# A change to a kernel

A Trainium2 kernel in raw Bass. Each change is traced through the code before it is run; then its result is given, and at the end why.

## The inputs

From the reference program:

~~~python
kernel_name = 'mk_conv_preact_d4_conv_nchw256_r4_035449'
~~~

The reference program's inputs, by name, type and shape:

~~~text
x: float32 [16, 64, 16, 16]
L0_conv_conv_w: float32 [68, 64]
L0_conv_conv_b: float32 [68]
L0_conv_fw3: float32 [64, 1, 3, 3]
L0_conv_fw5: float32 [64, 1, 5, 5]
L0_conv_fw7: float32 [64, 1, 7, 7]
L0_conv_key_w: float32 [1, 64]
L0_conv_key_b: float32 [1]
L0_conv_v1_w: float32 [4, 64]
L0_conv_v1_b: float32 [4]
L0_conv_ln_w: float32 [4]
L0_conv_ln_b: float32 [4]
L0_conv_v2_w: float32 [64, 4]
L0_conv_v2_b: float32 [64]
L1_conv_dw_w: float32 [64, 1, 3, 3]
L1_conv_dw_b: float32 [64]
L1_conv_om_w: float32 [216, 64]
L1_conv_om_b: float32 [216]
L1_conv_vp_w: float32 [64, 64]
L1_conv_vp_b: float32 [64]
L1_conv_op_w: float32 [64, 64]
L3_conv_alpha: float32 [64, 1, 1]
L3_conv_weight: float32 [64, 64, 3, 3]
~~~

## The kernel

This version passes the check below. Parts that the changes do not touch are left out, as marked.

~~~python
from contextlib import ExitStack
import concourse.bass as bass
from concourse import mybir
F32 = mybir.dt.float32
F16 = mybir.dt.float16
BF16 = mybir.dt.bfloat16
I32 = mybir.dt.int32
ALU = mybir.AluOpType
ACT = mybir.ActivationFunctionType
AX = mybir.AxisListType
B, C, HW, PX = 16, 64, 16, 256
P = 128
FULL = B * C * PX // P
NQ, N4 = 4, 4
G, C4, C2 = 8, 4, 2
TAPS = 9
MAPS = 27
NODE_BLOCKS = 32
REACH = 16
ARENA = 34816
SPLIT = 256.0
GN_EPS = 1e-5
SX_V1, SX_V2B, SX_DWB, SX_KEY, SX_N = 0, 32, 40, 48, 56
def bass_preact_convs(nc, x, toep3, toep5, toep7, toepd, pw0, pw1, pw2, bias_n, small_x, key_b,
                      row_n, v2_w, alpha, sign_w, out):
    scratch_hat = nc.dram_tensor("scratch_hat", (B * C * PX,), F32, kind="Internal").ap()
    scratch_x2 = nc.dram_tensor("scratch_x2", (B * C * PX,), F32, kind="Internal").ap()
    scratch_x3 = nc.dram_tensor("scratch_x3", (B * C * PX,), F32, kind="Internal").ap()
    ctx = ExitStack()
    with ctx:
        def sb(name, cols, dt=F32):
            return ctx.enter_context(nc.sbuf_tensor(name, [P, cols], dt))[:, :]
        def view(t, col, dims, p0=0, n=P):
            row = t.ap[0][0]
            return bass.AP(t.tensor, t.offset + p0 * row + col, [[row, n]] + [list(d) for d in dims])
        def dram(t, off, dims):
            return bass.AP(t.tensor, t.offset + off, [list(d) for d in dims])
        sems = {}
        def sem(name):
            if name not in sems:
                sems[name] = ctx.enter_context(nc.semaphore(name))
            return sems[name]
        xs = sb("xs", FULL)
        ident = sb("ident", P)
        fold4 = sb("fold4", N4)
        fold16 = sb("fold16", HW)
        mean256 = sb("mean256", P)
# ... lines 48 to 54 left out
        adj = sb("adj", 3 * P)
        adj16 = sb("adj16", 6 * P, F16)
        adj_last = sb("adj_last", 2 * P, F16)
        ident16 = sb("ident16", P, F16)
        identS = sb("identS", P, F16)
        raw0, raw1, raw2 = sb("raw0", 192), sb("raw1", 640), sb("raw2", 128)
        k1 = sb("k1", 2560)
# ... lines 62 to 74 left out
        arena = sb("arena", ARENA)
        def cut(lo, n):
            assert lo + n <= ARENA
            return arena[:, lo:lo + n]
# ... lines 79 to 86 left out
        SLOT = PX + HW
# ... lines 88 to 102 left out
        omX = cut(0, 32 * PX)
        vsh = [cut(8192 + b * 2560, 2560) for b in range(5)]
        hx = cut(20992, 3 * TAPS * PX)
        hy = cut(27904, 3 * TAPS * PX)
        xh1, xX, dwX = cut(20992, FULL), cut(23040, FULL), cut(25088, FULL)
        turns = sb("turns", 3 * FULL)
        dN = turns[:, 0:FULL]
        omN = [turns[:, FULL:2 * FULL], turns[:, 2 * FULL:3 * FULL]]
        ring = [turns[:, c * 1024:(c + 1) * 1024] for c in range(6)] + [cut(4608 + c * 1024, 1024) for c in range(3)]
        RING, PRODUCTS = len(ring), 48
        A = sb("A", 3 * PX)
        fold0 = turns[:, 3 * FULL - TAPS * PX:3 * FULL]
        fold = [cut(0, TAPS * PX), cut(TAPS * PX, TAPS * PX)]
        beyond = small.bitcast(BF16)
        oN = dN
        X64 = cut(0, 4096)
        XT, xx = cut(4096, 2048), cut(6144, 2048)
        sq = cut(8192, 2048)
        hm = cut(10240, 4096).bitcast(F16)
        wraw, wsgn = cut(12400, TAPS * P), cut(13600, 576).bitcast(BF16)
        HM = cut(14336, 2048).bitcast(F16)
        HH = cut(16384, 3072).bitcast(F16)
        MM = cut(19456, 3072).bitcast(F16)
        colacc = cut(22528, 48 * P)
        E = [cut(28672, 2048), cut(30720, 2048), cut(32768, 2048), cut(6144, 2048)]
        x2R = omN[0]
        xh2 = dN
        n2, rs = small[:, 0:32], small[:, 32:64]
        rowsum, row16, Ssum, dexp = small[:, 64:96], small[:, 96:128], small[:, 128:160], small[:, 160:192]
        rsS, simii = small[:, 192:224], small[:, 224:256]
        colsum = small[:, 300:332]
        o2, x3R = cut(0, 2048), cut(2048, 2048)
        x3N = cut(4096, 2048)
        sgn = cut(6144, 2048)
        apad = cut(8192, 1296).bitcast(BF16)
        yout = cut(10240, 2048)
        pstat = small[:, 256:272]
        pavg = small[:, 272:288]
        pvar = small[:, 288:296]
        ps = ctx.enter_context(nc.psum_tensor("ps", [P, 4096], F32))[:, :]
        def bank(b, n=512):
            return ps[:, b * 512:b * 512 + n]
        def turned(q, which):
            return bank((3 * q + which) % 8).bitcast(F16)
        free_turned = [[("HHMM", 1)], [("HM", 1)], [("HHMM", 2)], [("HHMM", 3)]]
        CONV_BANKS = 7
        pw_order = [(0, 0), (0, 1), (1, 0), (1, 1), (0, 2), (1, 2)]
        conv_order = [(l, i - l) for i in range(G + 2) for l in range(3) if 0 <= i - l < G]
        def ctx_sums(m):
            return sum(l > 0 for l, g in conv_order[:m + 1])
        def to_rows_in(t, nq):
            return view(t, nq * 512, [(HW, HW), (PX, C2), (1, HW)])
        def cols(t, base, slot, nq):
            return view(t, base + nq, [(HW, HW), (slot, 8), (NQ, N4)])
        W = TAPS * PX
        Vd = cut(8192, 4096)
        acc, term = cut(15872, FULL), cut(18432, FULL)
        hxS, hyS, prS = hx[:, 0:W], hy[:, 0:W], hy[:, W:2 * W]
        xprime, wrapped = sb("xprime", 1), sb("wrapped", 1)
        def slow_vector(dve):
            def settle():
                dve.drain()
# ... lines 165 to 215 left out
            dve.wait_ge(sem("slow_copied"), HW)
            dve.tensor_copy(ps[:, 0:FULL], acc).then_inc(sem("window_sum"), 1)
        def slow_tensor(pe):
            with pe.Fori(0, HW) as r:
                pe.wait_ge(sem("slow_used"), r + 1)
                for q in range(4):
                    ins = pe.matmul(bank(q), rot1, view(Vd, q * 4 * PX, [(2 * PX, 2), (1, PX)]), start=True, stop=True)
                ins.then_inc(sem("slow_turned"), 1)
            pe.wait_ge(sem("slow_turned"), HW)
        block = ctx.enter_context(nc.Block())
        def nat(t, c4):
            return dram(t, c4 * 512, [(2048, 8), (65536, 4), (16384, 4), (1, 512)])
        def quad(t, c4):
            return view(t, 0, [(512, 4), (1, 512)], 32 * c4, 32)
        def toeplitz(eng, wt, src, k, done):
            w = 8 * k
            for c8 in range(8):
                eng.dma_start(view(wt, c8 * 16 * w, [(1, 16 * w)], 16 * c8, 16),
                              dram(src, c8 * 256 * w, [(16 * w, 16), (1, 16 * w)])).then_inc(sem(done), 16)
        @block.sync
        def _(sp):
            for c4 in range(C4):
                sp.dma_start(quad(xs, c4), nat(x, c4)).then_inc(sem("x_in"), 16)
            sp.dma_start(sN, dram(bias_n, 0, [(13, 32), (0, 4), (1, 13)])).then_inc(sem("bias_in"), 16)
            sp.wait_ge(sem("wt3_zero"), 1)
            toeplitz(sp, wt3, toep3, 3, "wt3_in")
# ... lines 242 to 245 left out
            sp.wait_ge(sem("wtd_zero"), 1)
            toeplitz(sp, wtd, toepd, 3, "wtd_in")
            sp.dma_start(alphaT[:, :], dram(alpha, 0, [(0, 2), (1, 64)])).then_inc(sem("l3_in"), 16)
            for b in (0, 1, 3, 4):
                s = b - 2
                sp.wait_ge(sem("v0_ready"), 4)
                sp.wait_ge(sem("vsh_zero"), 5)
                lo, n = max(0, -s), P - abs(s)
                sp.dma_start(view(vsh[b], 0, [(1, 2560)], lo, n),
                             view(vsh[2], 0, [(1, 2560)], lo + s, n)).then_inc(sem("vsh_in"), 16)
            sp.wait_ge(sem("l3_in"), 16)
            sp.wait_ge(sem("x2_ready"), 4)
            for c4 in range(C4):
                sp.dma_start(nat(scratch_x2, c4), quad(xs, c4)).then_inc(sem("x2_out"), 16)
            sp.wait_ge(sem("x2_out"), 64)
            sp.wait_ge(sem("X64_in0"), 16)
            sp.wait_ge(sem("X64_in1"), 16)
            sp.dma_start(x2R, dram(scratch_x2, 0, [(64, P), (8192, 32), (1, 64)])).then_inc(sem("x2R_in"), 16)
            sp.wait_ge(sem("HHMM"), 4)
            for t in (HH, MM):
                sp.dma_start(t[:, 4096:6144], t[:, 0:2048]).then_inc(sem("wrap_in"), 16)
            sp.wait_ge(sem("wraw_zero"), 1)
            for b2 in range(2):
                sp.dma_start(view(wraw, b2 * 64, [(P, TAPS), (1, 64)], 64 * b2, 64),
                             dram(sign_w, 0, [(576, 64), (64, TAPS), (1, 64)])).then_inc(sem("l3_in"), 16)
            for h in (1, 0):
                sp.wait_ge(sem("x3_ready"), 2 - h)
                sp.dma_start(dram(scratch_x3, h * 131072, [(64, P), (8192, 16), (1, 64)]),
                             x3R[:, h * 1024:(h + 1) * 1024]).then_inc(sem(f"x3_out{h}"), 16)
            for i, q in enumerate((2, 3, 0, 1)):
                sp.wait_ge(sem("y_ready"), i + 1)
                sp.dma_start(dram(out, q * 65536, [(PX, P), (32768, 2), (1, PX)]),
                             view(yout, q * 512, [(PX, 2), (1, PX)])).then_inc(sem("y_out"), 16)
            sp.wait_ge(sem("y_out"), 64)
        @block.gpsimd
        def _(pool):
            done = [0]
            def link(ins):
                ins.then_inc(sem("pool_step"), 1)
                done[0] += 1
                pool.wait_ge(sem("pool_step"), done[0])
            def diagonal(t, col, dims, pattern, base, mult, fill):
                v = view(t, col, dims)
                link(pool.affine_select(out=v, in_=v, compare_op=ALU.not_equal, fill=fill, base=base,
                                        pattern=pattern, channel_multiplier=mult))
            link(pool.memset(ident, 0.0))
            v = ident
            pool.affine_select(out=v, in_=v, compare_op=ALU.not_equal, fill=1.0, base=0,
                               pattern=[[-1, P]], channel_multiplier=1).then_inc(sem("ident_ready"), 1)
# ... lines 295 to 298 left out
            for t, w, value in ((mean256, 16, 1.0 / 256), (pair_mean, 2, 0.5)):
# ... lines 300 to 303 left out
                last = pool.affine_select(out=v, in_=v, compare_op=ALU.is_ge, fill=0.0, base=w - 1,
                                          pattern=[[w, P // w], [0, w]], channel_multiplier=-1)
                last.then_inc(sem("means_ready"), 1)
                pool.wait_ge(sem("means_ready"), 1 if w == 16 else 2)
            pool.memset(wtd, 0.0).then_inc(sem("wtd_zero"), 1)
# ... lines 309 to 340 left out
            link(pool.memset(adj16[:, 4 * P:5 * P], 0.0))
            pool.tensor_copy(ident16, ident).then_inc(sem("graph_ready"), 1)
            pool.wait_ge(sem("x1_ready"), 8)
            for b in range(5):
# ... lines 345 to 360 left out
        def _(act):
            act.dma_start(raw0, dram(pw0, 0, [(192, 32), (0, 4), (1, 192)])).then_inc(sem("raw0_in"), 16)
            def load_table(func):
                act.activation(table_out, eps[:, :], func).then_inc(sem("table"), 1)
            act.wait_ge(sem("ones_ready"), 4)
            load_table(ACT.Sqrt)
            act.dma_start(sX, dram(small_x, 0, [(SX_N, 8), (0, 16), (1, SX_N)])).then_inc(sem("smallx_in"), 16)
            act.wait_ge(sem("keyb_zero"), 1)
            act.dma_start(keyb[0:64, :], dram(key_b, 0, [(0, 64), (1, 1)])).then_inc(sem("small_in"), 16)
            act.dma_start(rowN[0:16, :], dram(row_n, 0, [(0, 16), (1, 12)])).then_inc(sem("small_in"), 16)
            act.dma_start(v2raw[0:32, :], dram(v2_w, 0, [(8, 8), (64, 4), (1, 8)])).then_inc(sem("small_in"), 16)
            act.dma_start(raw1, dram(pw1, 0, [(640, 32), (0, 4), (1, 640)])).then_inc(sem("raw12_in"), 16)
            act.dma_start(raw2, dram(pw2, 0, [(128, 32), (0, 4), (1, 128)])).then_inc(sem("raw12_in"), 16)
            roots = [0]
            def root(dst, src, add_eps=True):
                roots[0] += 1
                act.wait_ge(sem("root_asked"), roots[0])
                act.activation(dst, src, ACT.Sqrt, bias=eps[0:dst.shape[0], :] if add_eps else 0.0).then_inc(sem("root_given"), 1)
            for h in range(2):
                root(rstd[:, 2 * h:2 * h + 2], view(mv, 4 * h + 1, [(2, 2)]))
# ... lines 381 to 398 left out
            def values(h):
                for s in range(2):
                    act.wait_ge(sem("value_done"), 2 * h + s + 1)
                    act.activation(view(omN[1], h * 1024 + s * PX, [(512, 2), (1, PX)]),
                                   view(bank(4 + 2 * s + h), 0, [(PX, 2), (1, PX)]),
                                   ACT.Identity, bias=sN[:, 11 + s:12 + s]).then_inc(sem("value_bias"), 1)
# ... lines 405 to 410 left out
            def evacuate(js, h):
                if js == 1:
                    act.wait_ge(sem("v0_ready"), 4)
                elif js > 1:
                    act.wait_ge(sem("maps_turned"), 4 * (js - 1))
                for s in range(2):
                    act.wait_ge(sem("maps_done"), 4 * js + 2 * h + s + 1)
                    act.activation(view(omN[js % 2], h * 1024 + s * PX, [(512, 2), (1, PX)]),
                                   view(bank(4 * (js % 2) + 2 * s + h), 0, [(PX, 2), (1, PX)]),
                                   ACT.Identity, bias=sN[:, 3 + 2 * js + s:4 + 2 * js + s]).then_inc(sem("maps_bias"), 1)
            W = TAPS * PX
            def sizes(dst, src, n, turned):
                act.wait_ge(sem("maps_turned"), turned)
                act.activation(dst[:, W:W + n], omX[:, src:src + n], ACT.Abs).then_inc(sem("sizes"), 1)
            def go_beyond(col, dst, n):
                act.wait_ge(sem("sizes"), col + 1)
                act.activation(beyond[:, 0:n], dst[:, W:W + n], ACT.Relu, bias=minus_one[:, :],
                               accum_out=over[:, col:col + 1]).then_inc(sem("over"), 1)
            def hats_x(ky, n, sides):
                act.wait_ge(sem("over"), 3 if ky == 0 else 4)
                for dx in range(3):
                    def taps(t, c):
                        return view(t, c + (3 * ky + dx) * PX, [(3 * PX, n), (1, PX)])
                    ins = act.activation(taps(hx, W), taps(hx, W), ACT.Identity, scale=nvalid[:, dx + 1:dx + 2],
                                         bias=valid[:, dx + 1:dx + 2])
                    if sides:
                        act.activation(taps(hx, 0), taps(omX, 2 * W), ACT.Relu, scale=nvalid[:, dx:dx + 1])
                        ins = act.activation(taps(hx, 2 * W), taps(omX, 2 * W), ACT.Relu, scale=valid[:, dx + 2:dx + 3])
                ins.then_inc(sem("hats_x"), 1)
# ... lines 440 to 443 left out
            evacuate(1, 1)
            go_beyond(0, hy, 8 * PX)
            evacuate(2, 0)
            sizes(hy[:, 8 * PX:], 8 * PX, PX, 8)
            go_beyond(1, hy[:, 8 * PX:], PX)
            evacuate(2, 1)
            evacuate(3, 0)
            sizes(hx, 2 * W, 6 * PX, 12)
            evacuate(3, 1)
            go_beyond(2, hx, 6 * PX)
            hats_x(0, 2, False)
            sizes(hx[:, 6 * PX:], 2 * W + 6 * PX, 3 * PX, 16)
            go_beyond(3, hx[:, 6 * PX:], 3 * PX)
            hats_x(2, 1, True)
            root(rstd[:, 0:4], view(mv, 1, [(2, 4)]))
            act.wait_ge(sem("xhat2"), 4)
            for c4 in range(C4):
                act.dma_start(nat(scratch_hat, c4), quad(xh2, c4)).then_inc(sem("hat_out"), 16)
            act.wait_ge(sem("hat_out"), 64)
            for h in range(2):
                act.dma_start(view(X64, h * 2048, [(1, 2048)], 0, 64),
                              dram(scratch_hat, h * 2048, [(4096, 64), (1, 2048)])).then_inc(sem(f"X64_in{h}"), 16)
            for q in range(4):
                act.wait_ge(sem("xt_done"), q + 1)
                act.activation(sq[:, q * 512:(q + 1) * 512], bank(q), ACT.Square).then_inc(sem("sq"), 1)
            for q in range(4):
                if q == 2:
                    root(rs, n2, add_eps=False)
                act.activation(XT[:, q * 512:(q + 1) * 512], bank(q), ACT.Copy).then_inc(sem("xt"), 1)
            for q in range(5):
                if q < 4:
                    act.wait_ge(sem("xx"), q + 1)
                    act.activation(view(hm, q * 2048, [(256, 8), (64, 2), (1, 64)]), view(xx, q * 512, [(64, 8), (0, 2), (1, 64)]),
                                   ACT.Copy).then_inc(sem("h_half"), 1)
                if q:
                    act.wait_ge(sem("m_half"), q)
                    act.activation(view(hm, q * 2048 - 1856, [(256, 8), (1, 64)]),
                                   view(hm, q * 2048 - 1920, [(256, 8), (1, 64)]), ACT.Copy).then_inc(sem("m_copy"), 1)
            for q in range(4):
                act.wait_ge(sem("turn_done"), 3 * q + 2)
                act.activation(HM[:, q * 1024:(q + 1) * 1024], turned(q, 1), ACT.Copy).then_inc(sem("HM"), 1)
            def span_exp(i, k):
                act.wait_ge(sem("span_done"), i + 1)
                act.activation(E[k], ps[:, (k % 2) * 2048:(k % 2 + 1) * 2048], ACT.Exp, scale=0.5 / SPLIT ** 2,
                               accum_out=rowsum[:, bass.ds(i, 1)]).then_inc(sem("exp_done"), 1)
            for i in range(4):
                span_exp(i, i)
            with act.Fori(1, NODE_BLOCKS // 4) as it:
                for k in range(4):
                    act.wait_ge(sem("col_near"), 4 * it + k - 2)
                    span_exp(4 * it + k, k)
            for t in range(2):
                act.wait_ge(sem("col_near"), NODE_BLOCKS - 2 + t)
                act.wait_ge(sem("far_done"), t + 1)
                for i in range(REACH):
                    c, row = i * P, REACH * (1 - t) + i
                    ins = act.activation(E[t][:, c:c + P], ps[:, t * 2048 + c:t * 2048 + c + P], ACT.Exp,
                                         scale=0.5 / SPLIT ** 2, accum_out=row16[:, row:row + 1])
                ins.then_inc(sem("exp_done"), 1)
                if t == 0:
                    act.wait_ge(sem("simii"), 1)
                    act.activation(dexp, simii, ACT.Exp, scale=0.5, bias=half[:, :]).then_inc(sem("dexp"), 1)
            act.wait_ge(sem("table"), 3)
            load_table(ACT.Sqrt)
            for h in (1, 0):
                act.wait_ge(sem(f"x3_out{h}"), 16)
                act.dma_start(view(x3N, h * 1024, [(PX, 4), (1, PX)]),
                              dram(scratch_x3, h * 131072, [(PX, P), (32768, 4), (1, PX)])).then_inc(sem(f"x3N_in{h}"), 16)
                root(rstd[:, 4 * h:4 * h + 4], pvar[:, 4 * h:4 * h + 4])
        @block.vector
        def _(dve):
            done = [0]
            def link(ins):
                ins.then_inc(sem("dve_step"), 1)
                done[0] += 1
                dve.wait_ge(sem("dve_step"), done[0])
            last, roots = [None], [0]
            def inverse_root(t, least=None, meanwhile=None):
                roots[0] += 1
                last[0].then_inc(sem("root_asked"), 1)
                if meanwhile is not None:
                    meanwhile()
                dve.wait_ge(sem("root_given"), roots[0])
                if least is not None:
                    link(dve.tensor_scalar(t, t, least, None, ALU.max))
                link(dve.reciprocal(t, t))
            def group_norm(dst, ready, before, first=0, n=NQ):
                images = range(first, first + n)
                for q in images:
                    before(q)
                    ins = dve.bn_stats(stats[:, 6 * q:6 * q + 6], xs[:, q * 512:(q + 1) * 512])
                link(ins)
                for q in images:
                    ins = dve.bn_aggr(mv[:, 2 * q:2 * q + 2], stats[:, 6 * q:6 * q + 6])
                last[0] = ins
                inverse_root(rstd[:, first:first + n])
                for q in images:
                    dve.tensor_scalar(dst[:, q * 512:(q + 1) * 512], xs[:, q * 512:(q + 1) * 512], mv[:, 2 * q:2 * q + 1],
                                      rstd[:, q:q + 1], ALU.subtract, ALU.mult).then_inc(sem(ready), 1)
# ... lines 543 to 548 left out
            dve.wait_ge(sem("ident_ready"), 1)
            dve.tensor_reduce(fold4, view(ident, 0, [(1, 4), (4, 32)]), AX.X, ALU.add).then_inc(sem("fold_ready"), 1)
            dve.tensor_reduce(fold16, view(ident, 0, [(1, 16), (16, 8)]), AX.X, ALU.add).then_inc(sem("fold_ready"), 1)
            dve.tensor_reduce(group_of[0:32, :], view(ident, 0, [(4, 8), (1, 4)], 0, 32), AX.X, ALU.add).then_inc(sem("fold_ready"), 1)
            dve.wait_ge(sem("fold_ready"), 3)
            dve.wait_ge(sem("raw0_in"), 16)
# ... lines 555 to 567 left out
            for h in range(2):
                dve.wait_ge(sem("l0_pw_bias"), 2 * h + 2)
                for nq in (2 * h, 2 * h + 1):
                    dve.transpose(cols(tX, 0, PX, nq), to_rows_in(tN, nq)).then_inc(sem("t_turned"), 1)
            dve.wait_ge(sem("l0_pw_bias"), 6)
            for nq in range(NQ):
                dve.transpose(cols(gX, 0, PX, nq), view(gN, nq * PX, [(HW, HW), (0, C2), (1, HW)])).then_inc(sem("g_turned"), 1)
            dve.wait_ge(sem("g_turned"), 4)
            dve.wait_ge(sem("t_turned"), 4)
            for m, (l, g) in enumerate(conv_order):
# ... lines 578 to 584 left out
                if l == 2:
                    dve.tensor_reduce(ctx_all[:, g * SLOT + PX:(g + 1) * SLOT], view(ctxs[2], g * PX, [(1, HW), (HW, HW)]),
                                      AX.X, ALU.add).then_inc(sem("rows3"), 1)
                link(dve.tensor_tensor(out=tmpg[:, 0:PX], in0=ctxs[l][:, sl], in1=gate, op=ALU.mult))
                dve.tensor_tensor(out=dst, in0=dst, in1=tmpg[:, 0:PX], op=ALU.add).then_inc(sem("ctx_summed"), 1)
                dve.wait_ge(sem("ctx_summed"), max(1, ctx_sums(m)))
            def global_gated(h):
                dve.wait_ge(sem("glob_done"), 1)
                link(dve.tensor_tensor(out=view(tmp, h * 1024, [(PX, 4), (HW, HW), (1, HW)]),
                                       in0=view(bank(0), h * 64, [(HW, 4), (0, HW), (1, HW)]),
                                       in1=view(gX, 3 * PX, [(0, 4), (HW, HW), (1, HW)]), op=ALU.mult))
            def global_added(h):
                link(dve.tensor_tensor(out=view(tmp, h * 1024, [(PX, 4), (1, PX)]),
                                       in0=view(ctx_all, 4 * h * SLOT, [(SLOT, 4), (1, PX)]),
                                       in1=view(tmp, h * 1024, [(PX, 4), (1, PX)]), op=ALU.add))
            def turned_back(nq):
                link(dve.transpose(to_rows_in(ctxs[0], nq), cols(tmp, 0, PX, nq)))
            dve.wait_ge(sem("kv_done"), 1)
# ... lines 603 to 607 left out
            link(dve.scalar_tensor_tensor(out=kS, in0=bank(7, PX), scalar=keyb[:, 0:1], in1=kC, op0=ALU.add, op1=ALU.add))
            dve.tensor_reduce(kmax[0:64, :], view(kS, 0, [(1, HW), (HW, HW)], 0, 64), AX.X, ALU.max).then_inc(sem("kmax"), 1)
            global_gated(0)
            dve.wait_ge(sem("kmax_turned"), 1)
            link(dve.tensor_reduce(gmax[0:16, :], view(bank(2), 0, [(1, 64)], 0, 16), AX.X, ALU.max))
            dve.tensor_scalar(diag[0:16, :], ident[0:16, 0:16], gmax[0:16, 0:1], None, ALU.mult).then_inc(sem("max_diag"), 1)
            global_gated(1)
            dve.wait_ge(sem("max_spread"), 1)
# ... lines 616 to 619 left out
            link(dve.tensor_tensor(out=kC[64:P, :], in0=kS[64:P, :], in1=kE[64:P, :], op=ALU.mult))
            dve.tensor_reduce(Ey[64:P, :], view(kE, 0, [(1, HW), (HW, HW)], 64, 64), AX.X, ALU.add).then_inc(sem("v1_rows"), 1)
            dve.tensor_reduce(Fy[64:P, :], view(kC, 0, [(1, HW), (HW, HW)], 64, 64), AX.X, ALU.add).then_inc(sem("v1_rows"), 1)
            global_added(1)
            dve.wait_ge(sem("v1_done"), 1)
# ... lines 625 to 644 left out
            link(dve.transpose(view(vaddN, 0, [(2 * HW, NQ), (HW, C2), (1, HW)]), view(vadd, 0, [(1, NQ), (HW, 8), (NQ, N4)])))
            def add_context(nq):
                for c2 in range(C2):
                    v = slice(nq * 512 + c2 * PX, nq * 512 + (c2 + 1) * PX)
                    dve.scalar_tensor_tensor(out=xs[:, v], in0=xs[:, v], scalar=vaddN[:, (2 * nq + c2) * HW:(2 * nq + c2) * HW + 1],
                                             in1=ctxs[0][:, v], op0=ALU.add, op1=ALU.add).then_inc(sem("x1_ready"), 1)
                dve.wait_ge(sem("x1_ready"), 2 * nq + 2)
            for h in range(2):
                group_norm(xh1, "xhat1", add_context, 2 * h, 2)
            dve.wait_ge(sem("xhat1"), 4)
            for nq in range(NQ):
                dve.transpose(cols(xX, 0, PX, nq), to_rows_in(xh1, nq)).then_inc(sem("xX_turned"), 1)
            dve.wait_ge(sem("dw_bias"), G)
            for nq in range(NQ):
                dve.transpose(to_rows_in(dN, nq), cols(dwX, 0, PX, nq)).then_inc(sem("dN_ready"), 1)
            dve.wait_ge(sem("vsh_zero"), 5)
            for nq in range(NQ):
                dve.wait_ge(sem("value_bias"), 2 + 2 * (nq // 2))
                dve.transpose(cols(vsh[2], 2 * HW, 20 * HW, nq), to_rows_in(omN[1], nq)).then_inc(sem("v0_ready"), 1)
            W = TAPS * PX
            offy, mask = omX[:, 0:W], omX[:, W:2 * W]
            def turn_maps(js):
                for nq in range(NQ):
                    dve.wait_ge(sem("maps_bias"), 4 * js + 2 + 2 * (nq // 2))
                    dve.transpose(cols(omX, 8 * js * PX, PX, nq), to_rows_in(omN[js % 2], nq)).then_inc(sem("maps_turned"), 1)
            def mask_hats(k, n, distances):
                for a in distances:
                    v = hy[:, a * W + k * PX:a * W + (k + n) * PX]
                    dve.tensor_tensor(out=v, in0=v, in1=mask[:, k * PX:(k + n) * PX], op=ALU.mult).then_inc(sem("masked"), 1)
            def side_hats_y(k, n):
                dve.tensor_scalar(hy[:, 2 * W + k * PX:2 * W + (k + n) * PX], offy[:, k * PX:(k + n) * PX], 0.0, None, ALU.max)
                dve.tensor_scalar(hy[:, k * PX:(k + n) * PX], offy[:, k * PX:(k + n) * PX], 0.0, -1.0, ALU.min,
                                  ALU.mult).then_inc(sem("hats_y"), 1)
            def middle_hats_y(k, n, part):
                dve.wait_ge(sem("over"), part)
                v = hy[:, W + k * PX:W + (k + n) * PX]
                dve.tensor_scalar(v, v, -1.0, 1.0, ALU.mult, ALU.add).then_inc(sem("hats_y"), 1)
            def row_folds(by, bufs):
                first = True
                for dy in range(3):
                    ay = by - dy
                    if not 0 <= ay < 3:
                        continue
                    link(dve.tensor_tensor(out=view(bufs[0 if first else 1], 0, [(3 * PX, 3), (PX, 3), (1, PX)]),
                                           in0=view(hy, ay * W + dy * 3 * PX, [(PX, 3), (0, 3), (1, PX)]),
                                           in1=view(hx, dy * 3 * PX, [(PX, 3), (W, 3), (1, PX)]), op=ALU.mult))
                    if not first:
                        link(dve.tensor_tensor(out=bufs[0], in0=bufs[0], in1=bufs[1], op=ALU.add))
                    first = False
            def row_weights(f):
                link(dve.tensor_tensor(out=A[:, PX:2 * PX], in0=f[:, 2 * PX:3 * PX], in1=f[:, 4 * PX:5 * PX], op=ALU.add))
                dve.tensor_tensor(out=A[:, PX:2 * PX], in0=A[:, PX:2 * PX], in1=f[:, 6 * PX:7 * PX], op=ALU.add)
                link(dve.tensor_tensor(out=view(A, 0, [(2 * PX, 2), (1, PX)]), in0=view(f, PX, [(4 * PX, 2), (1, PX)]),
                                       in1=view(f, 3 * PX, [(4 * PX, 2), (1, PX)]), op=ALU.add))
                return [f[:, 0:PX], A[:, 0:PX], A[:, PX:2 * PX], A[:, 2 * PX:3 * PX], f[:, 8 * PX:9 * PX]]
# ... lines 700 to 729 left out
            dve.wait_ge(sem("over"), 4)
            dve.tensor_reduce(oversum, over, AX.X, ALU.add).then_inc(sem("over_rows"), 1)
            weights = row_weights(fold0)
            dve.wait_ge(sem("over_all"), 1)
# ... lines 734 to 770 left out
            dve.wait_ge(sem("window_sum"), 1)
            for nq in range(NQ):
                dve.transpose(to_rows_in(oN, nq), cols(ps, 0, PX, nq)).then_inc(sem("window_turned"), 1)
            dve.wait_ge(sem("window_turned"), 4)
            dve.memset(scr16, 0.0).then_inc(sem("window_done"), 1)
            def add_output(q):
                if q % 2 == 0:
                    for s in range(2):
                        dve.wait_ge(sem("op_done"), q + s + 1)
                        v = view(xs, q * 512 + s * PX, [(512, 2), (1, PX)])
                        ins = dve.tensor_tensor(out=v, in0=v, in1=view(bank(4 + q + s), 0, [(PX, 2), (1, PX)]), op=ALU.add)
                        ins.then_inc(sem("x2_ready"), 1)
                dve.wait_ge(sem("x2_ready"), 2 * (q // 2) + 2)
            group_norm(xh2, "xhat2", add_output)
            for q in range(4):
                dve.wait_ge(sem("sq"), q + 1)
                last[0] = dve.tensor_reduce(n2[:, 8 * q:8 * q + 8], view(sq, q * 512, [(64, 8), (1, 64)]), AX.X, ALU.add)
            inverse_root(rs, 1e-8)
            link(dve.tensor_scalar(rsS, rs, SPLIT, None, ALU.mult))
            link(dve.tensor_tensor(out=simii, in0=n2, in1=rs, op=ALU.mult))
            dve.tensor_tensor(out=simii, in0=simii, in1=rs, op=ALU.mult).then_inc(sem("simii"), 1)
            for q in range(5):
                if q < 4:
                    dve.wait_ge(sem("xt"), q + 1)
                    dve.tensor_tensor(out=view(xx, q * 512, [(64, 8), (1, 64)]), in0=view(XT, q * 512, [(64, 8), (1, 64)]),
                                      in1=view(rsS, q * 8, [(1, 8), (0, 64)]), op=ALU.mult).then_inc(sem("xx"), 1)
                if q:
                    dve.wait_ge(sem("h_half"), q)
                    dve.tensor_tensor(out=view(hm, q * 2048 - 1920, [(256, 8), (1, 64)]),
                                      in0=view(xx, q * 512 - 512, [(64, 8), (1, 64)]),
                                      in1=view(hm, q * 2048 - 2048, [(256, 8), (1, 64)]), op=ALU.subtract).then_inc(sem("m_half"), 1)
            for q in range(4):
                for t, (dst, which) in enumerate(((HH, 0), (MM, 2))):
                    dve.wait_ge(sem("turn_done"), 3 * q + which + 1)
                    dve.tensor_copy(dst[:, q * 1024:(q + 1) * 1024], turned(q, which)).then_inc(sem("HHMM"), 1)
            def add_span(i, k):
                dve.wait_ge(sem("exp_done"), i + 1)
                for name, lo, hi in (("col_far", 8, REACH), ("col_near", 1, 8)):
                    dve.wait_ge(sem(name), i + 1)
                    cc = colacc[:, bass.ds((i + lo) * P, (hi - lo) * P)]
                    dve.tensor_tensor(out=cc, in0=cc, in1=E[k][:, lo * P:hi * P], op=ALU.add).then_inc(sem(name), 1)
            with dve.Fori(0, NODE_BLOCKS // 4) as it:
                for k in range(4):
                    add_span(4 * it + k, k)
            dve.wait_ge(sem("col_far"), NODE_BLOCKS + 1)
            dve.wait_ge(sem("col_near"), NODE_BLOCKS + 1)
            dve.tensor_tensor(out=colacc[:, 0:2048], in0=colacc[:, 0:2048], in1=colacc[:, 4096:6144],
                              op=ALU.add).then_inc(sem("col_folded"), 1)
            dve.wait_ge(sem("x2R_in"), 16)
            for h in (1, 0):
                n, c = slice(16 * h, 16 * h + 16), h * 1024
                dve.wait_ge(sem("exp_done"), NODE_BLOCKS + 2 - h)
                dve.wait_ge(sem("col_turned"), 2 - h)
                dve.tensor_tensor(out=Ssum[:, n], in0=rowsum[:, n], in1=row16[:, n], op=ALU.add)
                link(dve.tensor_reduce(colsum[:, n], view(ps, (1 - h) * 2048, [(P, 16), (1, P)]), AX.X, ALU.add))
                dve.wait_ge(sem("dexp"), 1)
                link(dve.tensor_tensor(out=Ssum[:, n], in0=Ssum[:, n], in1=colsum[:, n], op=ALU.add))
                link(dve.reciprocal(Ssum[:, n], Ssum[:, n]))
                link(dve.tensor_tensor(out=Ssum[:, n], in0=Ssum[:, n], in1=dexp[:, n], op=ALU.mult))
                link(dve.tensor_tensor(out=view(o2, c, [(64, 16), (1, 64)]), in0=view(XT, c, [(64, 16), (1, 64)]),
                                       in1=view(Ssum, 16 * h, [(1, 16), (0, 64)]), op=ALU.mult))
                dve.scalar_tensor_tensor(out=x3R[:, c:c + 1024], in0=o2[:, c:c + 1024], scalar=0.0, in1=x2R[:, c:c + 1024],
                                         op0=ALU.max, op1=ALU.add).then_inc(sem("x3_ready"), 1)
            dve.wait_ge(sem("apad_zero"), 1)
            for h in (1, 0):
                dve.wait_ge(sem(f"x3N_in{h}"), 16)
                pst, pav, pvr, rsd = (t[:, 8 * h:8 * h + 8] if t is pstat or t is pavg else t[:, 4 * h:4 * h + 4]
                                      for t in (pstat, pavg, pvar, rstd))
                for b in range(4 * h, 4 * h + 4):
                    ins = dve.bn_stats(stats[:, 6 * b:6 * b + 6], x3N[:, b * PX:(b + 1) * PX])
                link(ins)
                for b in range(4 * h, 4 * h + 4):
                    ins = dve.bn_aggr(mv[:, 2 * b:2 * b + 2], stats[:, 6 * b:6 * b + 6])
                link(ins)
                means, variances = view(mv, 8 * h, [(2, 4)]), view(mv, 8 * h + 1, [(2, 4)])
                dve.tensor_copy(pst[:, 0:4], means)
# ... lines 847 to 850 left out
                link(dve.tensor_tensor(out=pvr, in0=pav[:, 0:4], in1=pav[:, 0:4], op=ALU.mult))
                last[0] = dve.tensor_tensor(out=pvr, in0=pav[:, 4:8], in1=pvr, op=ALU.subtract)
                inverse_root(rsd)
                for b in range(4):
                    v = slice((4 * h + b) * PX, (4 * h + b + 1) * PX)
                    ins = dve.tensor_scalar(sgn[:, v], x3N[:, v], pav[:, b:b + 1], rsd[:, b:b + 1], ALU.subtract, ALU.mult)
                link(ins)
                dve.tensor_scalar(view(apad, h * 4 * 324 + 19, [(324, 4), (18, 16), (1, 16)]),
                                  view(sgn, h * 1024, [(PX, 4), (16, 16), (1, 16)]), alphaT[:, 0:1], 0.5,
                                  ALU.is_gt, ALU.subtract).then_inc(sem("apad"), 1)
            for i, q in enumerate((2, 3, 0, 1)):
                dve.wait_ge(sem("l3_done"), i + 1)
                dve.tensor_tensor(out=yout[:, q * 512:(q + 1) * 512], in0=x3N[:, q * 512:(q + 1) * 512],
                                  in1=bank(2 + q), op=ALU.add).then_inc(sem("y_ready"), 1)
        @block.tensor
        def _(pe):
            def pointwise(dst, w, nset, s, src, h, ready):
                for c2 in range(C2):
                    ins = pe.matmul(dst, w[:, (c2 * nset + s) * P:(c2 * nset + s + 1) * P],
                                    view(src, h * 1024 + c2 * PX, [(512, 2), (1, PX)]), start=(c2 == 0), stop=(c2 == 1))
                ins.then_inc(sem(ready), 1)
            def depthwise(dst, wt, k, src, g, ready):
                r = k // 2
                rows = [0] + [d for d in range(-r, r + 1) if d]
                for n, dy in enumerate(rows):
                    y0, y1 = max(0, -dy), HW - max(0, dy)
                    ins = pe.matmul(view(dst, y0 * HW, [(1, (y1 - y0) * HW)]), view(wt, g * k + dy + r, [(8 * k, P)]),
                                    view(src, g * PX + (y0 + dy) * HW, [(1, (y1 - y0) * HW)]),
                                    start=(n == 0), stop=(n == k - 1))
                ins.then_inc(sem(ready), 1)
            def key_values(g):
                pe.wait_ge(sem("rows3"), g + 1)
                pe.wait_ge(sem("ctx_summed"), ctx_sums(conv_order.index((2, g))))
                pe.wait_ge(sem("kvk_ready"), 2)
                return pe.matmul(bank(7, SLOT), kvk[:, g * P:(g + 1) * P], ctx_all[:, g * SLOT:(g + 1) * SLOT],
                                 start=(g == 0), stop=(g == G - 1))
            def warm_up(n, b=7):
                for _ in range(n):
                    ins = pe.matmul(bank(b, P), ident, ident, start=True, stop=True)
                ins.then_inc(sem("warm"), 1)
# ... lines 891 to 919 left out
            pe.wait_ge(sem("kmax"), 1)
            pe.transpose(view(bank(2), 0, [(1, 64)], 0, 16), kmax[0:64, :], ident[0:64, 0:64]).then_inc(sem("kmax_turned"), 1)
            pe.wait_ge(sem("max_diag"), 1)
            pe.wait_ge(sem("ones_ready"), 4)
# ... lines 924 to 929 left out
            pe.wait_ge(sem("v1_relu"), 1)
            pe.transpose(view(bank(2), 320, [(1, HW)], 0, 32), vwide[0:16, :], ident[0:16, 0:16]).then_inc(sem("v1_turned"), 1)
            pe.wait_ge(sem("vdiag"), 1)
            pe.wait_ge(sem("v2k_ready"), 1)
# ... lines 934 to 936 left out
            def values(h):
                for s in range(2):
                    pointwise(bank(4 + 2 * s + h), k1, 10, 8 + s, xh1, h, "value_done")
# ... lines 940 to 949 left out
            def size_of_offsets():
                pe.wait_ge(sem("over_rows"), 1)
                pe.matmul(bank(4)[0:1, 0:1], oversum, ones[:, 0:1], start=True, stop=True).then_inc(sem("over_all"), 1)
# ... lines 953 to 963 left out
            far = pe.value_load(flag[0:1, 0:1], min_val=0, max_val=1)
            with pe.If(far == 0):
                for m in range(PRODUCTS):
                    pe.wait_ge(sem("window_prod"), m + 1 if m < PRODUCTS - 2 else m + 3)
                    for q in range(2):
                        ins = pe.matmul(bank(2 * (m % 2) + q), ident, view(ring[m % RING], 512 * q, [(1, 512)]),
                                        start=(m < 2), stop=(m >= PRODUCTS - 2))
                    ins.then_inc(sem("window_added"), 1)
            with pe.Else():
                slow_tensor(pe)
            pe.wait_ge(sem("k2_ready"), 1)
            for h in range(2):
                pe.wait_ge(sem("window_turned"), 2 * h + 2)
                for s in range(2):
                    pointwise(bank(4 + 2 * h + s), k2, 2, s, oN, h, "op_done")
            for q in range(4):
                pe.wait_ge(sem(f"X64_in{q // 2}"), 16)
                for j in range(8):
                    i = 8 * q + j
                    ins = pe.transpose(view(bank(q), 64 * j, [(1, 64)]), X64[0:64, i * P:(i + 1) * P], ident[0:64, 0:64])
                ins.then_inc(sem("xt_done"), 1)
            pe.wait_ge(sem("graph_ready"), 1)
            pe.wait_ge(sem("x2_ready"), 4)
            pe.wait_ge(sem("xt"), 4)
            warm_up(10)
            for q in range(4):
                pe.wait_ge(sem("h_half"), q + 1)
                pe.wait_ge(sem("m_half"), q + 1)
                pe.wait_ge(sem("m_copy"), q + 1)
                for which in range(3):
                    t = 3 * q + which
                    if t >= 8:
                        for name, n in free_turned[t - 8]:
                            pe.wait_ge(sem(name), n)
                    for j in range(8):
                        ins = pe.transpose(view(turned(q, which), P * j, [(1, P)]),
                                           view(hm, (8 * q + j) * 256 + 64 * which, [(1, P)]), ident16)
                    ins.then_inc(sem("turn_done"), 1)
            pe.wait_ge(sem("HM"), 4)
            pe.wait_ge(sem("HHMM"), 8)
            def half_products(dst, i, col, n):
                w = HM[:, i * P:(i + 1) * P]
                pe.matmul(dst, w, HH[:, col:col + n], start=True, stop=False)
                return pe.matmul(dst, w, MM[:, col:col + n], start=False, stop=True)
            def span(i, k, edges):
                if not isinstance(i, int) or i >= 2:
                    pe.wait_ge(sem("exp_done"), i - 1)
                b0 = (k % 2) * 4
                w = HM[:, bass.ds(i * P, P)]
                for q in range(4):
                    for t, m in enumerate((HH, MM)):
                        ins = pe.matmul(bank(b0 + q), w, m[:, bass.ds(i * P + 512 * q, 512)], start=(t == 0),
                                        stop=(t == 1 and q > 0))
                    if q == 0:
                        ins = pe.matmul(bank(b0, edges.ap[1][1]), identS, edges, start=False, stop=True)
                ins.then_inc(sem("span_done"), 1)
            even, odd = adj16[:, 0:3 * P], adj16[:, 3 * P:6 * P]
# ... lines 1021 to 1028 left out
            for t in range(2):
                pe.wait_ge(sem("exp_done"), NODE_BLOCKS - 1 + t)
                for i in range(REACH):
                    ins = half_products(view(ps, t * 2048 + i * P, [(1, P)]), i + REACH * (1 - t), (i + REACH * t) * P, P)
                ins.then_inc(sem("far_done"), 1)
            pe.wait_ge(sem("col_far"), NODE_BLOCKS + 1)
# ... lines 1035 to 1043 left out
            def pair_means(h):
                pe.wait_ge(sem("pstat"), 2 - h)
                pe.matmul(bank(h, 8), pair_mean, pstat[:, 8 * h:8 * h + 8], start=True, stop=True).then_inc(sem("pair_done"), 1)
# ... lines 1047 to 1060 left out
def kernel(**inputs):
# ... lines 1062 to 1067 left out
    args = [nc.dram_tensor(f"in_{n}", v.shape, mybir.dt.from_np(v.dtype), kind="ExternalInput").ap()
            for n, v in arrays.items()]
    args.append(nc.dram_tensor("out_0", (B * C * PX,), F32, kind="ExternalOutput").ap())
# ... lines 1071 to 1075 left out
    def toeplitz(ws):
        k = ws.shape[-1]
        r = k // 2
        t = np.zeros((8, HW, HW, 8, k), f)
        w = ws.reshape(8, 8, k, k).transpose(1, 0, 2, 3)
        for x in range(HW):
            for x1 in range(max(0, x - r), min(HW, x + r + 1)):
                t[:, x1, x] = w[..., x1 - x + r]
        return t
    def rows(w):
        return w.reshape(-1, 8, 4, 2).transpose(2, 1, 3, 0).reshape(32, 2, -1)
    def outs(v):
        return v.reshape(v.shape[:-1] + (8, 4, 2)).transpose(tuple(range(v.ndim - 1)) + (v.ndim + 1, v.ndim, v.ndim - 1)) \
                .reshape(v.shape[:-1] + (2, 32))
    def gates(v):
        g = np.zeros(v.shape[:-1] + (4, 8), f)
        g[..., 0:4] = v[..., None, :]
        return g.reshape(v.shape[:-1] + (1, 32))
    def groups(v, n):
        m = -(-n // 8) * 8
        t = np.zeros(v.shape[:-2] + (8, m), f)
        t[..., :n] = v
        t = t.reshape(v.shape[:-2] + (4, 2, m // 8, 8))
        d = v.ndim - 2
        return t.transpose(tuple(range(d)) + (d + 2, d + 1, d, d + 3)).reshape(v.shape[:-2] + (m // 8 * 2, 32))
    def maps(v):
        v = v.reshape(v.shape[:-1] + (8, 27))
        return np.concatenate([v[..., 0:18:2], v[..., 18:27], v[..., 1:18:2]], axis=-1)
# ... lines 1104 to 1123 left out
~~~

## The check

Each version is built for the chip and then run in the instruction-level simulator with its race detector on. The run must end, and the outputs must be finite and agree with the reference within bounds. A version can fail by a data race, a semaphore race, a deadlock, NaN or inf, wrong values, a read of memory that it has not written, or a refusal by the build. The simulator fills memory that was never written with NaN and refuses most reads of bytes that still belong to an earlier tile.

## Change 1, to the kernel above

~~~diff
--- before.py
+++ after.py
@@ -23,7 +23,6 @@
 SX_V1, SX_V2B, SX_DWB, SX_KEY, SX_N = 0, 32, 40, 48, 56
 def bass_preact_convs(nc, x, toep3, toep5, toep7, toepd, pw0, pw1, pw2, bias_n, small_x, key_b,
                       row_n, v2_w, alpha, sign_w, out):
-    scratch_hat = nc.dram_tensor("scratch_hat", (B * C * PX,), F32, kind="Internal").ap()
     scratch_x2 = nc.dram_tensor("scratch_x2", (B * C * PX,), F32, kind="Internal").ap()
     scratch_x3 = nc.dram_tensor("scratch_x3", (B * C * PX,), F32, kind="Internal").ap()
     ctx = ExitStack()
@@ -115,7 +114,6 @@
         fold = [cut(0, TAPS * PX), cut(TAPS * PX, TAPS * PX)]
         beyond = small.bitcast(BF16)
         oN = dN
-        X64 = cut(0, 4096)
         XT, xx = cut(4096, 2048), cut(6144, 2048)
         sq = cut(8192, 2048)
         hm = cut(10240, 4096).bitcast(F16)
@@ -143,7 +141,11 @@
         def bank(b, n=512):
             return ps[:, b * 512:b * 512 + n]
         def turned(q, which):
-            return bank((3 * q + which) % 8).bitcast(F16)
+            return bank((3 * q + which + 4) % 8).bitcast(F16)
+        def nodes(t, q):
+            return view(t, q * 512, [(1, 2), (P, C4), (2, 64)])
+        def by_block(t, h):
+            return view(t, 4 * h * 64, [(64, 4), (512, 4), (1, 64)])
         free_turned = [[("HHMM", 1)], [("HM", 1)], [("HHMM", 2)], [("HHMM", 3)]]
         CONV_BANKS = 7
         pw_order = [(0, 0), (0, 1), (1, 0), (1, 1), (0, 2), (1, 2)]
@@ -258,10 +260,8 @@
             for c4 in range(C4):
                 sp.dma_start(nat(scratch_x2, c4), quad(xs, c4)).then_inc(sem("x2_out"), 16)
             sp.wait_ge(sem("x2_out"), 64)
-            sp.wait_ge(sem("X64_in0"), 16)
-            sp.wait_ge(sem("X64_in1"), 16)
             sp.dma_start(x2R, dram(scratch_x2, 0, [(64, P), (8192, 32), (1, 64)])).then_inc(sem("x2R_in"), 16)
-            sp.wait_ge(sem("HHMM"), 4)
+            sp.wait_ge(sem("HHMM"), 8)
             for t in (HH, MM):
                 sp.dma_start(t[:, 4096:6144], t[:, 0:2048]).then_inc(sem("wrap_in"), 16)
             sp.wait_ge(sem("wraw_zero"), 1)
@@ -456,20 +456,13 @@
             go_beyond(3, hx[:, 6 * PX:], 3 * PX)
             hats_x(2, 1, True)
             root(rstd[:, 0:4], view(mv, 1, [(2, 4)]))
-            act.wait_ge(sem("xhat2"), 4)
-            for c4 in range(C4):
-                act.dma_start(nat(scratch_hat, c4), quad(xh2, c4)).then_inc(sem("hat_out"), 16)
-            act.wait_ge(sem("hat_out"), 64)
-            for h in range(2):
-                act.dma_start(view(X64, h * 2048, [(1, 2048)], 0, 64),
-                              dram(scratch_hat, h * 2048, [(4096, 64), (1, 2048)])).then_inc(sem(f"X64_in{h}"), 16)
             for q in range(4):
                 act.wait_ge(sem("xt_done"), q + 1)
                 act.activation(sq[:, q * 512:(q + 1) * 512], bank(q), ACT.Square).then_inc(sem("sq"), 1)
             for q in range(4):
-                if q == 2:
+                if q == 1:
                     root(rs, n2, add_eps=False)
-                act.activation(XT[:, q * 512:(q + 1) * 512], bank(q), ACT.Copy).then_inc(sem("xt"), 1)
+                act.activation(view(XT, q * 512, [(256, 2), (64, C4), (1, 64)]), nodes(ps, q), ACT.Copy).then_inc(sem("xt"), 1)
             for q in range(5):
                 if q < 4:
                     act.wait_ge(sem("xx"), q + 1)
@@ -481,7 +474,8 @@
                                    view(hm, q * 2048 - 1920, [(256, 8), (1, 64)]), ACT.Copy).then_inc(sem("m_copy"), 1)
             for q in range(4):
                 act.wait_ge(sem("turn_done"), 3 * q + 2)
-                act.activation(HM[:, q * 1024:(q + 1) * 1024], turned(q, 1), ACT.Copy).then_inc(sem("HM"), 1)
+                act.activation(view(HM, q * P, [(4 * P, 8), (1, P)]), view(turned(q, 1), 0, [(P, 8), (1, P)]),
+                               ACT.Copy).then_inc(sem("HM"), 1)
             def span_exp(i, k):
                 act.wait_ge(sem("span_done"), i + 1)
                 act.activation(E[k], ps[:, (k % 2) * 2048:(k % 2 + 1) * 2048], ACT.Exp, scale=0.5 / SPLIT ** 2,
@@ -784,7 +778,7 @@
             group_norm(xh2, "xhat2", add_output)
             for q in range(4):
                 dve.wait_ge(sem("sq"), q + 1)
-                last[0] = dve.tensor_reduce(n2[:, 8 * q:8 * q + 8], view(sq, q * 512, [(64, 8), (1, 64)]), AX.X, ALU.add)
+                last[0] = dve.tensor_reduce(view(n2, 8 * q, [(4, 2), (1, C4)]), nodes(sq, q), AX.X, ALU.add)
             inverse_root(rs, 1e-8)
             link(dve.tensor_scalar(rsS, rs, SPLIT, None, ALU.mult))
             link(dve.tensor_tensor(out=simii, in0=n2, in1=rs, op=ALU.mult))
@@ -802,7 +796,8 @@
             for q in range(4):
                 for t, (dst, which) in enumerate(((HH, 0), (MM, 2))):
                     dve.wait_ge(sem("turn_done"), 3 * q + which + 1)
-                    dve.tensor_copy(dst[:, q * 1024:(q + 1) * 1024], turned(q, which)).then_inc(sem("HHMM"), 1)
+                    dve.tensor_copy(view(dst, q * P, [(4 * P, 8), (1, P)]),
+                                    view(turned(q, which), 0, [(P, 8), (1, P)])).then_inc(sem("HHMM"), 1)
             def add_span(i, k):
                 dve.wait_ge(sem("exp_done"), i + 1)
                 for name, lo, hi in (("col_far", 8, REACH), ("col_near", 1, 8)):
@@ -826,9 +821,9 @@
                 dve.wait_ge(sem("dexp"), 1)
                 link(dve.tensor_tensor(out=Ssum[:, n], in0=Ssum[:, n], in1=colsum[:, n], op=ALU.add))
                 link(dve.reciprocal(Ssum[:, n], Ssum[:, n]))
-                link(dve.tensor_tensor(out=Ssum[:, n], in0=Ssum[:, n], in1=dexp[:, n], op=ALU.mult))
-                link(dve.tensor_tensor(out=view(o2, c, [(64, 16), (1, 64)]), in0=view(XT, c, [(64, 16), (1, 64)]),
-                                       in1=view(Ssum, 16 * h, [(1, 16), (0, 64)]), op=ALU.mult))
+                link(dve.tensor_tensor(out=Ssum[:, n], in0=Ssum[:, n], in1=view(dexp, 4 * h, [(1, 4), (8, 4)]), op=ALU.mult))
+                link(dve.tensor_tensor(out=view(o2, c, [(256, 4), (64, 4), (1, 64)]), in0=by_block(XT, h),
+                                       in1=view(Ssum, 16 * h, [(4, 4), (1, 4), (0, 64)]), op=ALU.mult))
                 dve.scalar_tensor_tensor(out=x3R[:, c:c + 1024], in0=o2[:, c:c + 1024], scalar=0.0, in1=x2R[:, c:c + 1024],
                                          op0=ALU.max, op1=ALU.add).then_inc(sem("x3_ready"), 1)
             dve.wait_ge(sem("apad_zero"), 1)
@@ -976,15 +971,14 @@
                 pe.wait_ge(sem("window_turned"), 2 * h + 2)
                 for s in range(2):
                     pointwise(bank(4 + 2 * h + s), k2, 2, s, oN, h, "op_done")
-            for q in range(4):
-                pe.wait_ge(sem(f"X64_in{q // 2}"), 16)
-                for j in range(8):
-                    i = 8 * q + j
-                    ins = pe.transpose(view(bank(q), 64 * j, [(1, 64)]), X64[0:64, i * P:(i + 1) * P], ident[0:64, 0:64])
-                ins.then_inc(sem("xt_done"), 1)
+            for nq in range(NQ):
+                pe.wait_ge(sem("xhat2"), nq + 1)
+                for q in range(4):
+                    ins = pe.transpose(view(bank(q), 8 * nq, [(P, C4), (1, 8), (32, N4)]), xh2[:, nq * 512 + q * P:nq * 512 + (q + 1) * P], ident)
+                    if nq == NQ - 1:
+                        ins.then_inc(sem("xt_done"), 1)
             pe.wait_ge(sem("graph_ready"), 1)
             pe.wait_ge(sem("x2_ready"), 4)
-            pe.wait_ge(sem("xt"), 4)
             warm_up(10)
             for q in range(4):
                 pe.wait_ge(sem("h_half"), q + 1)
@@ -992,6 +986,8 @@
                 pe.wait_ge(sem("m_copy"), q + 1)
                 for which in range(3):
                     t = 3 * q + which
+                    if 4 <= t < 8:
+                        pe.wait_ge(sem("xt"), t - 3)
                     if t >= 8:
                         for name, n in free_turned[t - 8]:
                             pe.wait_ge(sem(name), n)
~~~

### Trace

1. The hunks, in order:
 - `scratch_hat` and `X64` go.
 - `turned` moves four banks on; helpers `nodes` and `by_block` are new.
 - sync: the two `X64_in` waits go, and the wrap copy now waits `HHMM` 8 instead of 4.
 - scalar: the wait on `xhat2`, the `hat_out` stores and the `X64_in` loads go. The root moves to `q == 1`. `XT` and `HM` are written through permuted views.
 - vector: `n2`, `HH`, `MM`, `dexp` and `XT` are accessed through permuted views.
 - tensor: 16 full transposes from `xh2` into banks 0-3. The wait `xt` 4 becomes one wait per bank for t = 4..7.

2. Does the new transpose carry the old values? `nat`/`quad` put flat element c4·512 + g·2048 + n4·65536 + nq·16384 + e at partition 32c4+4g+n4, column nq·512+e. The old path read feature f = flat // 4096 and node = flat % 4096. That gives f = 16n4+4nq+g//2 and, with e = 128q+p, node block i = 16(g%2)+4c4+q.
 The new output column is 8nq+128c4+g+32n4 = 128c4+2f+(g%2). `nodes` reads [(1,2),(128,4),(2,64)], which is g%2, c4, f. So `XT` stores block i at slot s = 8q+4(g%2)+c4. For q=0, c4=0, g=0: i=0, s=0. For q=3, c4=3, g=7: i=31, s=31. For i=1 (q=1): s=8. The values agree, in a permuted block order.

3. Do the users of that order follow it? `n2` goes to 8q+4·gp+c4, which is s; `rsS`, `simii`, `xx` and `hm` stay in s. `HM`, `HH` and `MM` place piece j of q at block 4j+q; with j = 4gp+c4 this is i. The last is j=7, q=3: block 31, ending at 4096, inside `HM`. `Ssum`, `rowsum` and `colsum` are in i. `view(dexp, 4 * h, [(1, 4), (8, 4)])` reads 4h+a+8b for i = 16h+4a+b, which is s. `by_block(XT, h)` reads (4h+a+8b)·64, which also matches.

4. Is a strided fp32 transpose into PSUM sound, with four per bank? Each nq writes its own columns of a bank. The Trainium skill's PSUM page says that `first_mm` clears bits and not data, and that the half-word pairing concerns 1- and 2-byte transposes only; these are fp32. Data already in the bank therefore survive.

5. Are banks 0-3 free at the transposes, and is `xh2` written? `xhat2` nq+1 follows `add_output`, which needs `op_done`. The tensor queue passed `window_turned` 4 before that, so the vector reads of banks 0-3 are done. `xt_done` is raised only at nq=3, once per bank, and the skill states that matmuls complete in program order, so `xt_done` q+1 means bank q is full.

6. Does the shift of `turned` meet a pending read? t=0..3 use banks 4-7, whose `op_done` sums were read before `x2_ready` 4. t=4..7 use banks 0-3 and wait `xt` 1..4, the scalar copies of exactly those banks; the Square reads precede them on the same engine. t=8..11 reuse banks 4-7, the banks of t=0..3; `free_turned` lists HHMM 1, HM 1, HHMM 2, HHMM 3, the right copies. No conflict arises.

7. Can the new waits lock up? The root at `q == 1` needs all four `sq`, which are issued before it. `xt` 4 comes before any `h_half` on scalar, and `h_half` 2 is already needed at t=3. `HHMM` 8 needs the last turn, which does not need the wrap. No cycle is visible.

8. Does the removal of the `X64_in` waits free `x2R` too early? `x2R` is `omN[0]`, in `turns`. Its DMA still follows `x2_ready` 4, hence the window matmuls and `op_done`. That order remains.

9. Which later writers touch `XT` while the permuted reads run? `XT` is `cut(4096, 2048)` and `x3N` is also `cut(4096, 2048)`. Scalar does, for h=1 first, `act.wait_ge(sem(f"x3_out{h}"), 16)` and then loads `view(x3N, h * 1024, ...)`, arena 5120..6143. `x3_out1` follows only `x3_ready` 1, the end of the vector loop's h=1 trip.
 The h=0 trip then reads `by_block(XT, 0)`: slots 8b+a, columns 0-255, 512-767, 1024-1279 and 1536-1791. The last two ranges, arena 5120-5375 and 5632-5887, lie inside the h=1 load.

10. Does anything order those two? Before the change, h=0 read `XT` columns 0-1023 and the load wrote 1024-2047: disjoint. Now the load would have to wait for the h=0 product. Scalar waits `table`, then `x3_out1`; sync sends that store on `x3_ready` 1 alone. The h=0 trip waits `exp_done`, `col_turned` and `dexp`, none of which the load raises or waits for. The mirrored case closes: the h=0 load waits `x3_out0`, after both products. So the h=1 load and the h=0 read have no edge on any schedule, even if the store's latency usually lets the read go first.

11. One build question: `Ssum[:, n]` is [128,16] while the `dexp` view is [128,4,4]. The element counts are equal; whether the builder demands equal shapes is not shown, so H stays a smaller possibility.

12. Forecast: the arithmetic, banks and semaphore counts hold. The permuted `XT` reads break the half-by-half reuse of that buffer by `x3N`, so the race detector should report a DMA write against an unordered vector read. The shape question is the only competitor for an earlier failure.

Verdict before the run: it fails with a data race (chance of passing: 5 in 100).

### Result

The version failed with a data race.

~~~text
RaceCondition: Single-core race (core 0)
WRITE(arena) without proper synchronization with prior op READ(arena) which is DVE instruction #395, but this WRITE is only synchronized with DVE instructions through #389. The current op is SDMA packets on HWDGE queue of Activation (qActDynamicHW) engines 0,1,2,3,4,5,6,7,8,9,10,11,12,13,14,15 (#7 on engine 0).
Prior Instruction I-1462 : DVE TensorTensor wait:S[dve_step]>=96 out=[dt.float32@arena_set:[[34816, 128], [1, 1024]]] in=[dt.float32@arena_set+4096:[[34816, 128], [64, 4], [512, 4], [1, 64]], dt.float32@small_set+128:[[1200, 128], [1, 16], [0, 64]]] op=AluOpType.mult  update:S[dve_step]++1
Current Instruction I-570 : ACT DMACopy wait:S[x3_out1]>=16 out=[dt.float32@arena_set+5120:[[34816, 128], [256, 4], [1, 256]]] in=[dt.float32@scratch_x3_set+131072:[[256, 128], [32768, 4], [1, 256]]] queue=qActDynamicHW mode=Copy oob_is_err=True cce_op=AluOpType.bypass single_packet=False ant_dge_precooked=True  update:S[x3N_in1]+=16
~~~

## Trying a fix

Steps 9 and 10 found it: DVE #395 reads `by_block(XT, 0)` from `arena_set+4096`; the Activation DMA writes `arena_set+5120` after `x3_out1`, covering DVE only through #389. Scalar must wait `x3_ready` 2, raised after both products, before loading either half of `x3N`.

~~~diff
--- before.py
+++ after.py
@@ -500,4 +500,5 @@
             act.wait_ge(sem("table"), 3)
             load_table(ACT.Sqrt)
+            act.wait_ge(sem("x3_ready"), 2)
             for h in (1, 0):
                 act.wait_ge(sem(f"x3_out{h}"), 16)
~~~

The h=0 product is linked before the instruction that raises `x3_ready` to 2, so both `XT` reads precede both loads. That trip needs `exp_done` 34, `col_turned` 2 and `dexp`; scalar's own contributions are issued before the new wait, so no cycle appears. The permutations agree on recount, and the run already built the `dexp` operand. A small risk remains in what follows the first load, which the stopped run never reached. Chance of passing: 92 in 100.

The patched version passed the check.

The run confirms that `x3_ready` 2 orders both `XT` reads before either load; the patched version was not run on a chip. It cures the fault and keeps the permuted layout. It gives up the overlap of the h=1 load with the h=0 trip; the h=1 store still goes on `x3_ready` 1. The lines that raise `col_turned` are left out, so the claim that no cycle appears rests partly on them; the passing run bears it out. "Scalar must wait" is too strong: placing `x3N` on bytes whose readers and writers have all finished by `x3_ready` 1 would also serve.

## Why change 1 failed

The code gives the rule: a load into reused bytes needs an edge from each read of those bytes, and a semaphore raised after the first half covers the first half alone. Before the change disjoint column halves kept the h=0 read and the h=1 load apart; no wait did. The Trainium skill's architecture page calls unsynced concurrent access a real hazard, so a chip could get wrong values; timing not run.

The trace in hindsight. The forecast was right, by the real cause. Step 9 decided it, and step 10 is borne out by the message. The clause "the store's latency usually lets the read go first" in step 10 was a guess: the message gives the read as the prior operation in this one run, but neither "usually" nor the store's latency as the reason is shown. The doubt in step 11 about the `dexp` view's shape is settled: the version was built and ran past that multiply, and the patched version keeps the line and passes. Step 1 is loose: the views through which `XT` and `n2` are written run over consecutive columns, and the permuting view there is `nodes`, on the reads of `ps` and `sq`. The trace named no second fault, and the passing run showed none.

To carry over. When a change permutes the order in which a buffer's blocks are stored, recompute which columns each trip reads and compare them with any tile that reuses the buffer part by part.
